# A change to a kernel

A Trainium2 kernel in raw Bass. Each change is traced through the code before it is run; then its result is given, and at the end why.

## The inputs

From the reference program:

~~~python
kernel_name = 'mk_decoder_preln_d2_seqx_r4_7cac3d'
~~~

The reference program's inputs, by name, type and shape:

~~~text
x: float32 [2, 1024, 256]
ctx_1024: float32 [2, 77, 256]
fside_BxSxS2_0: float32 [2, 1024, 77]
L0_attn_in_proj_w: float32 [1024, 256]
L0_attn_conv_w: float32 [512, 1, 4]
L0_attn_conv_b: float32 [512]
L0_attn_x_proj_w: float32 [48, 512]
L0_attn_dt_proj_w: float32 [512, 16]
L0_attn_dt_proj_b: float32 [512]
L0_attn_A_log: float32 [512, 16]
L0_attn_D: float32 [512]
L0_attn_out_proj_w: float32 [256, 512]
L0_xattn_Wq: float32 [256, 256]
L0_xattn_bq: float32 [256]
L0_xattn_Wk: float32 [256, 256]
L0_xattn_bk: float32 [256]
L0_xattn_Wv: float32 [256, 256]
L0_xattn_bv: float32 [256]
L0_xattn_Wo: float32 [256, 256]
L0_xattn_bo: float32 [256]
L0_xattn_distance_scaling: float32 []
L0_ffn_wg: float32 [256, 8]
L0_ffn_w1: float32 [8, 256, 1024]
L0_ffn_w2: float32 [8, 1024, 256]
L1_attn_ln1_g: float32 [256]
L1_attn_ln1_b: float32 [256]
L1_attn_ln2_g: float32 [256]
L1_attn_ln2_b: float32 [256]
L1_attn_ln3_g: float32 [256]
L1_attn_ln3_b: float32 [256]
L1_attn_w_pot: float32 [256, 2]
L1_attn_b_pot: float32 [2]
L1_attn_w_bk: float32 [2, 256]
L1_attn_b_bk: float32 [256]
L1_attn_w_qkv: float32 [256, 1536]
L1_attn_b_qkv: float32 [1536]
L1_attn_w_out: float32 [512, 256]
L1_attn_b_out: float32 [256]
L1_attn_w_ff1: float32 [256, 1024]
L1_attn_b_ff1: float32 [1024]
L1_attn_w_ff2: float32 [1024, 256]
L1_attn_b_ff2: float32 [256]
L1_xattn_Wq: float32 [256, 256]
L1_xattn_bq: float32 [256]
L1_xattn_Wk: float32 [256, 256]
L1_xattn_bk: float32 [256]
L1_xattn_Wv: float32 [256, 256]
L1_xattn_bv: float32 [256]
L1_xattn_Wo: float32 [256, 256]
L1_xattn_bo: float32 [256]
L1_ffn_gate_w: float32 [8, 256]
L1_ffn_w1: float32 [8, 1024, 256]
L1_ffn_w2: float32 [8, 256, 1024]
L1_ffn_w3: float32 [8, 1024, 256]
~~~

## The kernel

This version passes the check below. Parts that the changes do not touch are left out, as marked.

~~~python
from contextlib import ExitStack
import concourse.bass as bass
from concourse import mybir
from concourse.bass import ds
ALU = mybir.AluOpType
ACT = mybir.ActivationFunctionType
F32 = mybir.dt.float32
BF16 = mybir.dt.bfloat16
F32R = mybir.dt.float32r
U32 = mybir.dt.uint32
AX_X = mybir.AxisListType.X
P = 128
B, S, D = 2, 1024, 256
T = B * S
NT = T // P
TB = S // P
KD = D // P
# ... lines 18 to 20 left out
        self.eng, self.sem, self.n, self.base, self.k = eng, sem, 0, None, 0
# ... lines 22 to 36 left out
        self.base, self.k, self.per = i * per + self.n, 0, per
    def leave(self, trips):
        assert self.k == self.per, (self.k, self.per)
        self.base, self.n = None, self.n + trips * self.per
class LayerNorm:
    def __init__(self, g, ctx, name, src, dst, dstT, banks, gain=None, bias=None, split=None, stats=None, arrived=None):
        nc = g.nc
        self.g, self.src, self.dst, self.dstT, self.banks = g, src, dst, dstT, banks
        self.gain, self.bias, self.split = gain, bias, split
        sem = g.semaphores(name + "_")
        self.chain, self.var_ready, self.std_ready = sem("chain"), sem("var_ready"), sem("std_ready")
        self.xn_ready, self.tp_ready, self.xt_ready = sem("xn_ready"), sem("tp_ready"), sem("xt_ready")
        self.hi_ready, self.lo_ready = sem("hi_ready"), sem("lo_ready")
        if split:
            self.hi, self.lo = split
        sb = lambda n, s: ctx.enter_context(nc.sbuf_tensor(f"{name}_{n}", s, F32))
# ... lines 53 to 59 left out
        ch = Chain(dve, self.chain)
# ... lines 61 to 80 left out
    def dve_low(self, dve, t):
        dve.wait_ge(self.hi_ready, t + 1)
        n = slice(t * P, (t + 1) * P)
        dve.tensor_tensor(self.lo[:, :, n], self.bank_view(t), self.hi[:, :, n].bitcast(F32), ALU.subtract).then_inc(self.lo_ready, 1)
    def bank_view(self, t):
        return self.banks[t % len(self.banks)][:, 0:D].rearrange("p (k n) -> p k n", k=KD)
    def act(self, act):
        self.act_std(act)
        self.act_transposed(act)
    def act_std(self, act):
        act.wait_ge(self.var_ready, 1)
        act.activation(self.std[:, :], self.mv[:, :, 1], ACT.Sqrt, bias=self.g.eps[:, 0:1]).then_inc(self.std_ready, 1)
    def act_transposed(self, act):
# ... lines 94 to 121 stand in the diff
    return pe.matmul(out, al, bh, start=False, stop=last)
class G:
    def __init__(self, nc):
        self.nc, self.made = nc, []
# ... lines 126 to 139 left out
def same_place(nc, name, shape, dtype):
    with nc.sbuf_tensor(name, shape, dtype) as t:
        return t
def setup(g, ctx, a):
    nc = g.nc
    sb = lambda n, s, dt=F32: ctx.enter_context(nc.sbuf_tensor(n, s, dt))
    g.X = sb("X", [P, NT, D])
    g.XTr = same_place(nc, "XTr", [P, KD, T], F32R)
    g.XT = sb("XT", [P, KD, T])
    g.ident = sb("ident", [P, P])
    g.upper = sb("upper", [P, P])
    g.ones = sb("ones", [P, P])
# ... lines 152 to 154 left out
    g.PS = [g.ps[:, i, :] for i in range(8)]
    const_chain = g.semaphores("s_")("const_chain")
    g.x_loaded = [nc.alloc_semaphore(name=f"x_loaded{j}") for j in range(NT // 4)]
    with nc.Block() as block:
# ... lines 159 to 163 left out
        def _(pool):
# ... lines 165 to 170 left out
            ch.add(pool.affine_select(out=g.ident[:, :], in_=g.ident[:, :], compare_op=ALU.not_equal, fill=1.0,
                                      base=0, pattern=[[-1, P]], channel_multiplier=1))
            ch(pool.affine_select(out=g.upper[:, :], in_=g.ones[:, :], compare_op=ALU.is_ge, fill=0.0,
                                  base=0, pattern=[[1, P]], channel_multiplier=-1))
DI, NS, DC, R = 512, 16, 4, 16
# ... lines 176 to 179 left out
TC = W // P
NU = NS * CI
UR, HR, YR, AR, CR = 2, 8, 8, 6, 2
LAG = 5
# ... lines 184 to 187 left out
def mamba(g, a):
    nc = g.nc
    PS = g.PS
    with ExitStack() as ctx:
        sb = lambda n, s, dt=F32: ctx.enter_context(nc.sbuf_tensor(n, s, dt))
        sem = g.semaphores("m_")
# ... lines 194 to 202 left out
        XN = sb("m_XN", [P, TC, D])
# ... lines 204 to 211 left out
        BT = sb("BT", [P, 2, TC, NS])
        ZT = sb("ZT", [P, TC, DI])
        GD = sb("GD", [P, TC, CI, P])
        CB = sb("CB", [P, CR, 4, W])
# ... lines 216 to 224 left out
        rstd_ready, xn_ready = sem("rstd_ready"), sem("xn_ready")
        ones_ready, diag_ready, na_ready = sem("ones_ready"), sem("diag_ready"), sem("na_ready")
        xt_full, xt_ready = sem("xt_full"), sem("xt_ready")
# ... lines 228 to 230 left out
        xp_full, xp_ready, bt_full, bt_ready = sem("xp_full"), sem("xp_ready"), sem("bt_full"), sem("bt_ready")
# ... lines 232 to 724 left out
NH, HD, SK = 16, 16, 77
HALF = NH // 2
HW = HALF * SK
NCH = -(-HW // P)
# ... lines 729 to 733 left out
def attention(g, a, pre, sparse):
    nc = g.nc
    ps, PS = g.ps, g.PS
    with ExitStack() as ctx:
        sb = lambda n, s, dt=F32: ctx.enter_context(nc.sbuf_tensor(pre + n, s, dt))
        sem = g.semaphores(pre)
# ... lines 740 to 752 left out
        zeros = sb("zeros", [P, NCH * P])
        if sparse:
            SC = sb("SC", [P, NT, NH, SK])
# ... lines 756 to 766 left out
        else:
            LB = sb("LB", [P, NT, SK])
            scaling = sb("scaling", [P, 2])
            SC = sb("SC", [P, 2, NH, SK])
# ... lines 771 to 773 left out
        VD = nc.dram_tensor(pre + "values", (B, 2, NCH * P * P), F32).ap()
        loaded, hm, vz = sem("loaded"), sem("hm"), sem("vz")
        ln = LayerNorm(g, ctx, pre + "ln", g.X, XN, g.XT, PS[0:4], stats=g.x_stats)
# ... lines 777 to 796 left out
        with nc.Block() as block:
# ... lines 798 to 1025 left out
            def _(dve):
# ... lines 1027 to 1038 left out
                if sparse:
# ... lines 1040 to 1045 left out
                    def thresholds(half):
                        n = NT * NH // 2
                        R = slice(half * n, (half + 1) * n)
# ... lines 1049 to 1097 left out
                def add_out(i):
                    row = g.X[:, ds(i, 1), :].rearrange("p a (c n) -> p (a c) n", n=P)
# ... lines 1100 to 1162 left out
E = 8
F = 1024
FC = F // P
CAP = T // E
CB = CAP // P
NTE = NT * E
BIG = float(1 << 20)
class Router:
    def __init__(self, g, ctx, pre):
        nc = g.nc
        self.g = g
        sb = lambda n, s, dt=F32: ctx.enter_context(nc.sbuf_tensor(pre + "r_" + n, s, dt))
        sem = g.semaphores(pre + "r_")
        self.sb = sb
        self.wg = sb("wg", [P, KD, E])
        self.L, self.EX, self.A1, self.A2 = (sb(n, [P, NT, E]) for n in ("L", "EX", "A1", "A2"))
        self.TOT, self.CUM, self.first = (sb(n, [P, E, NT]) for n in ("TOT", "CUM", "first"))
        self.OH = sb("OH", [P, NT, E])
        self.PL = sb("PL", [P, NT, E])
        self.e8 = sb("e8", [P, E])
        self.logits_ready, self.exp_in, self.exp_out = sem("logits_ready"), sem("exp_in"), sem("exp_out")
        self.oh_ready, self.count_ready, self.const = sem("oh_ready"), sem("count_ready"), sem("const")
    def pool(self, pool):
        pool.iota(self.e8[:, :], pattern=[[1, E]], base=-E, channel_multiplier=0,
                  allow_small_or_imprecise_dtypes=True).then_inc(self.const, 1)
        pool.memset(self.first[:, :, :], 1.0).then_inc(self.const, 1)
        pool.wait_ge(self.const, 2)
# ... lines 1190 to 1200 stand in the diff
        pe.matmul(self.g.PS[5][:, 0:NTE], self.g.upper[:, :], oh, start=True, stop=True)
        pe.matmul(self.g.PS[6][:, 0:NTE], self.g.ones[:, :], oh, start=True, stop=True).then_inc(self.count_ready, 1)
    def wide(self, x):
        return x.unsqueeze(2).to_broadcast([P, NT, E])
    def row(self, x):
        return x.unsqueeze(1).to_broadcast([P, NT, E])
    def dve_first(self, dve, ch, best, onehot, low):
        ch(dve.tensor_tensor(self.A1[:, :, :], best, self.row(self.e8[:, :]), ALU.mult))
        ch(dve.tensor_reduce(low, self.A1[:, :, :], AX_X, ALU.min))
        ch(dve.tensor_tensor(onehot, self.row(self.e8[:, :]), self.wide(low), ALU.is_equal))
    def dve_places(self, dve, ch):
        dve.sem_inc(self.oh_ready, 1)
        dve.wait_ge(self.count_ready, 1)
        dve.wait_ge(self.const, 3)
        flat = lambda x: x[:, :, :].rearrange("p e t -> p (e t)")
        ch(dve.tensor_copy(self.TOT[:, :, :], self.g.PS[6][:, 0:NTE].rearrange("p (t e) -> p e t", e=E)))
        ch(dve.tensor_tensor_scan(flat(self.CUM), flat(self.first), flat(self.TOT), 0.0, ALU.mult, ALU.add))
        ch(dve.tensor_tensor(self.TOT[:, :, :], self.CUM[:, :, :], self.TOT[:, :, :], ALU.subtract))
        ch(dve.tensor_tensor(self.PL[:, :, :], self.g.PS[5][:, 0:NTE].rearrange("p (t e) -> p t e", e=E),
                             self.TOT[:, :, :].rearrange("p e t -> p t e"), ALU.add))
        ch(dve.tensor_scalar(self.PL[:, :, :], self.PL[:, :, :], 1.0, None, ALU.subtract))
def ffn0(g, a):
    nc, PS = g.nc, g.PS
    with ExitStack() as ctx:
        sb = lambda n, s, dt=F32: ctx.enter_context(nc.sbuf_tensor("f0_" + n, s, dt))
        sem = g.semaphores("f0_")
        WR = 2
        w1, w2 = sb("w1", [P, WR, KD, F]), sb("w2", [P, WR, FC, D])
        XN = sb("XN", [P, NT, D])
        rt = Router(g, ctx, "f0_")
        gate, low, loc, slot, keep, gk, t1 = (sb(n, [P, NT]) for n in ("gate", "low", "loc", "slot", "keep", "gk", "t1"))
        put, get = sb("put", [P, NT], U32), sb("get", [P, NT], U32)
        zeros = sb("zeros", [P, 2 * D])
        DI = sb("DI", [P, 2, CB, D])
        DIT = sb("DIT", [P, 2, 2, KD, CAP], F32R)
# ... lines 1236 to 1238 left out
        EO = sb("EO", [P, 2, CB, D])
        rows_in = nc.dram_tensor("f0_rows_in", (E * CAP, D), F32).ap()
        rows_out = nc.dram_tensor("f0_rows_out", (E * CAP, D), F32).ap()
        ln = LayerNorm(g, ctx, "f0_ln", g.X, XN, g.XT, PS[0:4], stats=g.x_stats)
        chain, wg_loaded = sem("chain"), sem("wg_loaded")
        w_loaded = [sem(f"w_loaded{i}") for i in range(WR)]
        zeroed, cleared = sem("zeroed"), sem("cleared")
        slots_ready, scattered = sem("slots_ready"), sem("scattered")
        di_loaded = [sem(f"di_loaded{i}") for i in range(2)]
        dtp_ready, dit_ready = sem("dtp_ready"), sem("dit_ready")
        h_ready, ht_ready, eo_ready, eo_copied = sem("h_ready"), sem("ht_ready"), sem("eo_ready"), sem("eo_copied")
        stored = [sem(f"stored{i}") for i in range(2)]
        gathered = [sem(f"gathered{i}") for i in range(NT // 4)]
        wh_ready, wl_ready, ditl_ready, hth_ready = sem("wh_ready"), sem("wl_ready"), sem("ditl_ready"), sem("hth_ready")
        added = sem("added")
        with nc.Block() as block:
# ... lines 1255 to 1372 left out
            def _(dve):
# ... lines 1374 to 1377 left out
                lg = PS[4][:, 0:NTE].rearrange("p (t e) -> p t e", e=E)
# ... lines 1379 to 1396 left out
                for e in range(E):
                    for s in range(CB):
                        dve.wait_ge(dit_ready, CB * e + s + 1)
                        rows = slice(s * P, (s + 1) * P)
                        dve.tensor_tensor(DIT[:, 1, e % 2, :, rows], PS[s][:, 0:D].rearrange("p (k n) -> p k n", k=KD),
                                          DIT[:, 0, e % 2, :, rows].bitcast(F32), ALU.subtract).then_inc(ditl_ready, 1)
# ... lines 1403 to 1406 left out
                for t in range(NT):
                    if t % 4 == 0:
                        dve.wait_ge(gathered[t // 4], 16 * 4)
                    dve.scalar_tensor_tensor(g.X[:, t, :], XN[:, t, :], gk[:, t:t + 1], g.X[:, t, :], ALU.mult, ALU.add).then_inc(added, 1)
                    g.keep_stats(dve, g.stats, g.X, added, t)
# ... lines 1412 to 1417 stand in the diff
    with ExitStack() as ctx:
        sb = lambda n, s, dt=F32: ctx.enter_context(nc.sbuf_tensor("f1_" + n, s, dt))
        sem = g.semaphores("f1_")
        WSZ = 2 * KD * F + FC * D
        PART = WSZ // 3
        W = sb("W", [P, 4 * WSZ], F32R)
# ... lines 1424 to 1453 stand in the diff
        stored = [sem(f"stored{i}") for i in range(2)]
        gathered = [sem(f"gathered{i}") for i in range(NT // 4)]
        hi_ready, lo_ready, ditl_ready, htl_ready = sem("hi_ready"), sem("lo_ready"), sem("ditl_ready"), sem("htl_ready")
        added, room_free, out_stored = sem("added"), sem("room_free"), sem("out_stored")
        WPARTS = ("f1_w1", "f1_w3", "f1_w2")
        def high_part(p):
            at = (p // 3 % 2) * 2 * WSZ + p % 3 * PART
            return W[:, at:at + PART]
        def low_part(p):
            at = (p // 3 % 2) * 2 * WSZ + WSZ + p % 3 * PART
            return W[:, at:at + PART]
        with nc.Block() as block:
            @block.sync
            def _(sp):
                sp.dma_start(rt.wg[:, :, :], a["f1_wg"]).then_inc(wg_loaded, 16)
# ... lines 1469 to 1493 stand in the diff
                sp.wait_ge(out_stored, 16 * (NT // 4))
            @block.gpsimd
            def _(pool):
# ... lines 1497 to 1502 stand in the diff
                        pool.dma_start(stage[:, p % 3, :], a[WPARTS[p % 3]][p // 3]).then_inc(w_loaded[p % 3], 16)
                def split(e):
                    for q in range(3):
                        p = 3 * e + q
                        hi, lo = high_part(p), low_part(p)
                        if e == 2:
                            pool.wait_ge(w_first[q], 16 * 3)
                        else:
                            pool.wait_ge(w_loaded[q], 16 * (e - 2))
                        pool.tensor_tensor(hi, stage[:, q, :], zeros[:, 0:1].to_broadcast([P, PART]), ALU.add).then_inc(hi_ready, 1)
                        pool.wait_ge(hi_ready, p + 1)
                        pool.tensor_tensor(lo, stage[:, q, :], hi.bitcast(F32), ALU.subtract).then_inc(lo_ready, 1)
# ... lines 1515 to 1527 stand in the diff
                    pool.wait_ge(eo_ready, last + 1)
# ... lines 1529 to 1554 stand in the diff
                    room = pe.value_load(tabi[0:1, 1, k:k + 1], min_val=0, max_val=2 * WSZ)
                    pe.wait_ge(lo_ready, ex * 3 + 2)
                    pe.wait_ge(ditl_ready, k + 1)
                    for w, ready, used in ((0, h1_ready, sg_ready), (1, h3_ready, hh_ready)):
                        if k >= 1:
                            pe.wait_ge(used, k)
                        for hf in range(2):
                            for kd in range(KD):
                                at = room + (w * KD * F + kd * F + hf * 512)
                                ins = products(pe, PS[2 * w + hf][:, :], DIT[:, 0, k % 2, kd, :], DIT[:, 1, k % 2, kd, :],
# ... lines 1565 to 1587 left out
                pe.sem_inc(eo_ready, 1)
                take_rows(0)
                for k in range(MB + 1):
                    if k >= 1:
                        turn(k - 1)
                    if k + 1 < MB:
                        take_rows(k + 1)
                    if k < MB:
                        now = up(k)
                    if k >= 1:
                        down(k - 1, *before)
# ... lines 1599 to 1618 stand in the diff
                            act.wait_ge(htp_ready, 2 * (k - 1) + hf + 1)
                            act.activation(HT[:, 0, (k - 1) % 2, 4 * hf:4 * hf + 4, :], PS[7 if hf else 4][:, :].rearrange("p (c n) -> p c n", c=4),
                                           ACT.Copy).then_inc(ht_ready, 1)
                    if k + 1 < MB:
                        rows(k + 1)
                    if k < MB:
                        act.wait_ge(h1_ready, k + 1)
# ... lines 1626 to 1654 stand in the diff
                    if banned is not None:
                        ch(dve.tensor_tensor(v3(rt.A1), v3(MK), banned, ALU.mult))
                        ch(dve.tensor_tensor(v3(MK), v3(MK), v3(rt.A1), ALU.subtract))
                    dve.wait_ge(rt.exp_out, q + 1)
# ... lines 1659 to 1707 stand in the diff
                            dve.wait_ge(ht_ready, 2 * (k - 1) + hf + 1)
                            dve.tensor_tensor(HT[:, 1, (k - 1) % 2, 4 * hf:4 * hf + 4, :], PS[7 if hf else 4][:, :].rearrange("p (c n) -> p c n", c=4),
                                              HT[:, 0, (k - 1) % 2, 4 * hf:4 * hf + 4, :].bitcast(F32), ALU.subtract).then_inc(htl_ready, 1)
                    if k + 1 < MB:
                        rows_lo(k + 1)
                    if k < MB:
                        dve.wait_ge(sg_ready, k + 1)
# ... lines 1715 to 1722 stand in the diff
                                dve.wait_ge(added, 8 * j + t % 4 + 1)
                            dve.scalar_tensor_tensor(g.X[:, t, :], GR[:, t, q, :], m[:, t:t + 1], g.X[:, t, :], ALU.mult,
                                                     ALU.add).then_inc(added, 1)
CL = 32
NC = S // CL
PAIRS, HDW = 4, 64
ETA, DT_STEP, FLOOR = 0.1, 0.01, 0.1
GS = 8
NG = CL // GS
def mixer1(g, a):
    nc = g.nc
    with ExitStack() as ctx:
        Hrow = ctx.enter_context(nc.sbuf_tensor("Hrow", [P, NT, D], F32))
        x = Scratch(nc)
        XN = ctx.enter_context(nc.sbuf_tensor("h_XN", [P, NT, D], F32))
        w = MixerWeights(g, ctx)
        POT = same_place(nc, "r_POT", [2, T], F32)
        lo = ctx.enter_context(nc.sbuf_tensor("mix_lo", [P, KD, T], F32R))
# ... lines 1741 to 1747 left out
        sb = lambda n, s, dt=F32: ctx.enter_context(g.nc.sbuf_tensor("mix_" + n, s, dt))
# ... lines 1749 to 1769 left out
    for dst, name in names:
# ... lines 1771 to 1780 left out
            self.sp = sb("sp", [P, 5, CL + NT])
# ... lines 1782 to 1795 left out
def mixer_core(g, a, Hrow, XN, x, POT, w, halves):
    nc, PS, ps = g.nc, g.PS, g.ps
    NP = PAIRS
    NQ = 2 * PAIRS * P
    with ExitStack() as ctx:
        sb = lambda n, s, dt=F32: ctx.enter_context(nc.sbuf_tensor("h_" + n, s, dt))
        sem = g.semaphores("h_")
# ... lines 1803 to 1807 left out
        GR = sb("GR", [3, T])
# ... lines 1809 to 1825 left out
        hi, lo = halves
        CH, Dn, DD, nDi, sp, CT, tm, mx, rc = x.CH, x.Dn, x.DD, x.nDi, x.sp, x.CT, x.tm, x.mx, x.rc
# ... lines 1828 to 1833 left out
        xn_ready, tp_ready, xt_ready = sem("xn_ready"), sem("tp_ready"), sem("xt_ready")
        bp_ready, bp_added, pot_scaled, pot_ready, pot_copied = (
            sem(n) for n in ("bp_ready", "bp_added", "pot_scaled", "pot_ready", "pot_copied"))
# ... lines 1837 to 1854 left out
        xr_ready, xr_turned, hi_ready, lo_ready = sem("xr_ready"), sem("xr_turned"), sem("hi_ready"), sem("lo_ready")
# ... lines 1856 to 1904 left out
                def low_first(k):
                    pool.wait_ge(uh_ready, KD)
                    for c in range(2):
                        n = slice(c * 512, (c + 1) * 512)
                        pool.tensor_tensor(w.l1[:, k, n], w.w1[:, k, n], w.h1[:, k, n].bitcast(F32), ALU.subtract).then_inc(ul_ready, 1)
# ... lines 1910 to 2483 left out
    nc, PS = g.nc, g.PS
    with ExitStack() as ctx:
        sb = lambda n, s, dt=F32: ctx.enter_context(nc.sbuf_tensor("g_" + n, s, dt))
        sem = g.semaphores("g_")
        bf1, bf2, h1, l1, h2, l2 = w.bf1, w.bf2, w.h1, w.l1, w.h2, w.l2
        hi, lo = halves
# ... lines 2490 to 2561 left out
def build(nc, a, out, which=range(6)):
    g = G(nc)
    g.out = out
    with ExitStack() as ctx:
        setup(g, ctx, a)
        g.end_stage()
        for stage in [STAGES[w] for w in which]:
# ... lines 2569 to 2572 left out
        with nc.semaphore("stored") as stored, nc.Block() as block:
# ... lines 2574 to 2639 left out
    rows = r.results[0]["out_rows"]
    return np.ascontiguousarray(rows.transpose(1, 0, 2)).reshape(B, S, D)
~~~

## The check

Each version is built for the chip and then run in the instruction-level simulator with its race detector on. The run must end, and the outputs must be finite and agree with the reference within bounds. A version can fail by a data race, a semaphore race, a deadlock, NaN or inf, wrong values, a read of memory that it has not written, or a refusal by the build. The simulator fills memory that was never written with NaN and refuses most reads of bytes that still belong to an earlier tile.

## Change 1, to the kernel above

~~~diff
--- before.py
+++ after.py
@@ -94,28 +94,32 @@
         if self.dstT is None and not self.split:
             return
         for t in range(NT):
-            act.wait_ge(self.tp_ready, t + 1)
-            bank = self.banks[t % len(self.banks)]
-            if self.split:
-                act.activation(self.hi[:, :, t * P:(t + 1) * P], self.bank_view(t), ACT.Copy).then_inc(self.hi_ready, 1)
-                continue
-            if self.gain is None:
-                act.activation(self.dstT[:, :, t * P:(t + 1) * P],
-                               bank[:, 0:D].rearrange("p (k n) -> p k n", k=KD), ACT.Copy).then_inc(self.xt_ready, 1)
-            else:
-                for k in range(KD):
-                    ins = act.activation(self.dstT[:, k, t * P:(t + 1) * P], bank[:, k * P:(k + 1) * P], ACT.Identity,
-                                         bias=self.bias[:, k:k + 1], scale=self.gain[:, k:k + 1])
-                ins.then_inc(self.xt_ready, 1)
+            self.act_tile(act, t)
+    def act_tile(self, act, t):
+        act.wait_ge(self.tp_ready, t + 1)
+        bank = self.banks[t % len(self.banks)]
+        if self.split:
+            act.activation(self.hi[:, :, t * P:(t + 1) * P], self.bank_view(t), ACT.Copy).then_inc(self.hi_ready, 1)
+            return
+        if self.gain is None:
+            act.activation(self.dstT[:, :, t * P:(t + 1) * P],
+                           bank[:, 0:D].rearrange("p (k n) -> p k n", k=KD), ACT.Copy).then_inc(self.xt_ready, 1)
+        else:
+            for k in range(KD):
+                ins = act.activation(self.dstT[:, k, t * P:(t + 1) * P], bank[:, k * P:(k + 1) * P], ACT.Identity,
+                                     bias=self.bias[:, k:k + 1], scale=self.gain[:, k:k + 1])
+            ins.then_inc(self.xt_ready, 1)
     def pe(self, pe):
         for t in range(NT):
-            pe.wait_ge(self.xn_ready, t + 1)
-            if t >= len(self.banks):
-                pe.wait_ge(self.lo_ready if self.split else self.xt_ready, t + 1 - len(self.banks))
-            bank = self.banks[t % len(self.banks)]
-            for k in range(KD):
-                ins = pe.transpose(bank[:, k * P:(k + 1) * P], self.dst[:, t, k * P:(k + 1) * P], self.g.ident[:, :])
-            ins.then_inc(self.tp_ready, 1)
+            self.pe_tile(pe, t)
+    def pe_tile(self, pe, t):
+        pe.wait_ge(self.xn_ready, t + 1)
+        if t >= len(self.banks):
+            pe.wait_ge(self.lo_ready if self.split else self.xt_ready, t + 1 - len(self.banks))
+        bank = self.banks[t % len(self.banks)]
+        for k in range(KD):
+            ins = pe.transpose(bank[:, k * P:(k + 1) * P], self.dst[:, t, k * P:(k + 1) * P], self.g.ident[:, :])
+        ins.then_inc(self.tp_ready, 1)
 def products(pe, out, ah, al, bh, bl, first, last):
     pe.matmul(out, ah, bh, start=first, stop=False)
     pe.matmul(out, ah, bl, start=False, stop=False)
@@ -1190,11 +1194,14 @@
         pool.memset(self.first[:, :, 0:1], 0.0).then_inc(self.const, 1)
     def pe_logits(self, pe, ln):
         for t in range(NT):
-            pe.wait_ge(ln.xt_ready, t + 1)
-            for kd in range(KD):
-                ins = pe.matmul(self.g.PS[4][:, t * E:(t + 1) * E], self.g.XT[:, kd, t * P:(t + 1) * P], self.wg[:, kd, :],
-                                start=(kd == 0), stop=(kd == KD - 1))
-        ins.then_inc(self.logits_ready, 1)
+            self.pe_logits_tile(pe, ln, t)
+    def pe_logits_tile(self, pe, ln, t):
+        pe.wait_ge(ln.xt_ready, t + 1)
+        for kd in range(KD):
+            ins = pe.matmul(self.g.PS[4][:, t * E:(t + 1) * E], self.g.XT[:, kd, t * P:(t + 1) * P], self.wg[:, kd, :],
+                            start=(kd == 0), stop=(kd == KD - 1))
+        if t == NT - 1:
+            ins.then_inc(self.logits_ready, 1)
     def pe_counts(self, pe):
         pe.wait_ge(self.oh_ready, 1)
         oh = self.OH[:, :, :].rearrange("p t e -> p (t e)")
@@ -1412,6 +1419,7 @@
                 g.keep_stats(dve, g.stats, g.X, added, NT)
     g.x_stats = g.stats
 MB = 2 * T // P + E - 1
+KEPT = 16
 def ffn1(g, a):
     nc, PS = g.nc, g.PS
     I32 = mybir.dt.int32
@@ -1424,30 +1432,45 @@
         stage = sb("stage", [P, 3, PART])
         XN = sb("XN", [P, NT, D])
         rt = Router(g, ctx, "f1_")
-        OH1, OH2, AB, MK = (sb(n, [P, NT, E]) for n in ("OH1", "OH2", "AB", "MK"))
+        OH1, OH2, AB, MK, LG = (sb(n, [P, NT, E]) for n in ("OH1", "OH2", "AB", "MK", "LG"))
         m1, m2, low, mult1, mult2, t1 = (sb(n, [P, NT]) for n in ("m1", "m2", "low", "mult1", "mult2", "t1"))
-        idx = [sb(f"idx{i}", [P, NT], U32) for i in range(2)]
+        SL, BK, LW = (sb(n, [P, 2, NT]) for n in ("SL", "BK", "LW"))
+        SLI = sb("SLI", [P, 2, NT], I32)
+        lane, tile_no, pair_no = sb("lane", [P, P]), sb("tile_no", [P, NT]), sb("pair_no", [P, 2])
+        slot_id = sb("slot_id", [P, MB])
+        slot_row = sb("slot_row", [P, MB], I32)
+        slot_out = sb("slot_out", [P, MB], U32)
         nb, start, ends = (sb(n, [P, E]) for n in ("nb", "start", "ends"))
         nbi = sb("nbi", [P, E], I32)
         blk = sb("blk", [P, MB])
         cmp = sb("cmp", [P, MB, E])
         tab = sb("tab", [P, 3, MB + 1])
         tabi = sb("tabi", [P, 3, MB + 1], I32)
-        zeros = sb("zeros", [P, 3 * D])
-        DI = sb("DI", [P, 3, D])
+        zeros = sb("zeros", [P, 2])
+        DI = sb("DI", [P, 4, D])
+        kept = g.XT[:, :, :].rearrange("p k n -> p (k n)").rearrange("p (b d) -> p b d", d=D)
         DIT = sb("DIT", [P, 2, 2, KD, P], F32R)
+        onehots = same_place(nc, "f1_onehots", [P, 2, NT, P + 3 * MB], BF16)
+        AH, EQ, BH = onehots[:, :, :, 0:P], onehots[:, :, :, P:P + MB], onehots[:, :, :, P + MB:P + 3 * MB]
         HT = sb("HT", [P, 2, 2, FC, P], F32R)
         SG, HH = (XN[:, 8 * q:8 * q + 8, :].rearrange("p t d -> p (t d)").rearrange("p (u f) -> p u f", f=F) for q in range(2))
         EO = sb("EO", [P, 2, D])
         GR = W[:, 0:2 * NT * D].bitcast(F32).rearrange("p (t q d) -> p t q d", q=2, d=D)
         rows_in = nc.dram_tensor("f1_rows_in", (MB * P, D), F32).ap()
         rows_out = nc.dram_tensor("f1_rows_out", (MB * P, D), F32).ap()
+        xn_rows = nc.dram_tensor("f1_xn_rows", (T + 1, D), F32).ap()
+        y_rows = nc.dram_tensor("f1_y_rows", (2 * T + 1, D), F32).ap()
         ln = LayerNorm(g, ctx, "f1_ln", g.X, XN, g.XT, PS[0:4], stats=g.x_stats)
         chain, wg_loaded = sem("chain"), sem("wg_loaded")
         w_first, w_loaded = ([sem(f"{n}{i}") for i in range(3)] for n in ("w_first", "w_loaded"))
-        zeroed, cleared, consts = sem("zeroed"), sem("cleared"), sem("consts")
-        slots_ready, scattered = sem("slots_ready"), sem("scattered")
-        di_loaded = [sem(f"di_loaded{i}") for i in range(3)]
+        zeroed, xn_stored, consts = sem("zeroed"), sem("xn_stored"), sem("consts")
+        slots_ready, eq_ready, ah_ready = sem("slots_ready"), sem("eq_ready"), sem("ah_ready")
+        bt_ready, bp_ready = sem("bt_ready"), sem("bp_ready")
+        ids_summed, ids_ready, scattered = sem("ids_summed"), sem("ids_ready"), sem("scattered")
+        first_in = [sem(f"first_in{i}") for i in range(KEPT)]
+        spill_in, spill_out, fetched = ([sem(f"{n}{i}") for i in range(4)] for n in ("spill_in", "spill_out", "fetched"))
+        slot_free = [sem(f"slot_free{i}") for i in range(MB - 2 - 2 * KEPT)]
+        di_loaded = [sem(f"di_loaded{i}") for i in range(4)]
         dtp_ready, dit_ready = sem("dtp_ready"), sem("dit_ready")
         h1_ready, h3_ready, sg_ready, hh_ready = sem("h1_ready"), sem("h3_ready"), sem("sg_ready"), sem("hh_ready")
         htp_ready, ht_ready, eo_ready, eo_copied = sem("htp_ready"), sem("ht_ready"), sem("eo_ready"), sem("eo_copied")
@@ -1469,25 +1492,38 @@
                 for q in range(3):
                     sp.dma_start(stage[:, q, :], a[WPARTS[q]][0]).then_inc(w_first[q], 16)
                 sp.wait_ge(zeroed, 1)
-                for q in range(MB // 3):
-                    sp.dma_start(rows_in[q * 3 * P:(q + 1) * 3 * P, :].rearrange("(p r) d -> p (r d)", r=3),
-                                 zeros[:, :]).then_inc(cleared, 16)
+                sp.dma_start(xn_rows[0:1, :].rearrange("a (p c) -> (a p) c", c=2), zeros[:, :]).then_inc(xn_stored, 16)
+                for j in range(NT // 4):
+                    sp.wait_ge(ln.xn_ready, 4 * (j + 1))
+                    sp.dma_start(xn_rows[1 + 4 * j * P:1 + 4 * (j + 1) * P, :].rearrange("(t p) d -> p t d", p=P),
+                                 XN[:, 4 * j:4 * j + 4, :]).then_inc(xn_stored, 16)
                 for p in range(3, 9):
                     sp.wait_ge(lo_ready, p - 2)
                     sp.dma_start(stage[:, p % 3, :], a[WPARTS[p % 3]][p // 3]).then_inc(w_first[p % 3], 16)
-                sp.wait_ge(scattered, 16 * 2 * NT)
+                for n in range(MB - KEPT):
+                    k = KEPT + n
+                    sp.wait_ge(spill_in[n % 4], 16 * (n // 4 + 1))
+                    sp.dma_start(rows_in[k * P:(k + 1) * P, :], DI[:, n % 4, :]).then_inc(spill_out[n % 4], 16)
                 LAG = 4
-                for k in range(MB + LAG):
+                for n in range(MB - KEPT + LAG):
+                    k = KEPT + n
                     if k < MB:
-                        if k >= 3:
-                            sp.wait_ge(dtp_ready, k - 2)
-                        sp.dma_start(DI[:, k % 3, :], rows_in[k * P:(k + 1) * P, :]).then_inc(di_loaded[k % 3], 16)
-                    if k >= LAG:
-                        o = k - LAG
+                        if n >= 4:
+                            sp.wait_ge(dtp_ready, k - 3)
+                        else:
+                            sp.wait_ge(spill_out[n], 16 * ((MB - KEPT + 3 - n) // 4))
+                        sp.dma_start(DI[:, n % 4, :], rows_in[k * P:(k + 1) * P, :]).then_inc(di_loaded[n % 4], 16)
+                    o = k - LAG
+                    if KEPT <= o < MB - 2:
                         sp.wait_ge(eo_copied, o + 1)
                         sp.dma_start(rows_out[o * P:(o + 1) * P, :], EO[:, o % 2, :]).then_inc(stored[o % 2], 16)
-                for n in range(2):
-                    sp.wait_ge(stored[n], 16 * ((MB + 1 - n) // 2))
+                for free in slot_free:
+                    sp.wait_ge(free, 16)
+                sp.wait_ge(scattered, 16 * (MB - len(slot_free)))
+                for j in range(NT // 4):
+                    sp.dma_start(GR[:, 4 * j:4 * j + 4, :, :],
+                                 y_rows[1 + 8 * j * P:1 + 8 * (j + 1) * P, :].rearrange("(t p q) d -> p t q d", p=P, q=2)).then_inc(
+                        gathered[j], 16)
                 for j in range(NT // 4):
                     sp.wait_ge(added, 8 * (j + 1))
                     sp.dma_start(g.out[:, 4 * j:4 * j + 4, :], g.X[:, 4 * j:4 * j + 4, :]).then_inc(out_stored, 16)
@@ -1497,6 +1533,12 @@
                 pool.memset(zeros[:, :], 0.0).then_inc(zeroed, 1)
                 rt.pool(pool)
                 pool.iota(blk[:, :], pattern=[[1, MB]], base=0, channel_multiplier=0,
+                          allow_small_or_imprecise_dtypes=True).then_inc(consts, 1)
+                pool.iota(lane[:, :], pattern=[[1, P]], base=0, channel_multiplier=0,
+                          allow_small_or_imprecise_dtypes=True).then_inc(consts, 1)
+                pool.iota(tile_no[:, :], pattern=[[1, NT]], base=0, channel_multiplier=0,
+                          allow_small_or_imprecise_dtypes=True).then_inc(consts, 1)
+                pool.iota(pair_no[:, :], pattern=[[1, 2]], base=1, channel_multiplier=2,
                           allow_small_or_imprecise_dtypes=True).then_inc(consts, 1)
                 def load(p):
                     if p < 3 * E:
@@ -1515,13 +1557,16 @@
                         pool.wait_ge(lo_ready, p + 1)
                         load(p + 3)
                 pool.wait_ge(zeroed, 1)
+                pool.wait_ge(xn_stored, 16 * (1 + NT // 4))
+                pool.wait_ge(ids_ready, 1)
+                for k in range(MB):
+                    n = k - KEPT
+                    if n >= 4:
+                        pool.wait_ge(spill_out[n % 4], 16 * (n // 4))
+                    pool.indirect_dma_start(out=kept[:, k, :] if n < 0 else DI[:, n % 4, :], out_offset=None, in_=xn_rows,
+                                            in_offset=bass.IndirectOffsetOnAxis(ap=slot_row[:, k:k + 1].bitcast(U32), axis=0),
+                                            bounds_check=T, oob_is_err=False).then_inc(first_in[k] if n < 0 else spill_in[n % 4], 16)
                 pool.wait_ge(slots_ready, 1)
-                pool.wait_ge(cleared, 16 * (MB // 3))
-                for t in range(NT):
-                    for q in range(2):
-                        pool.indirect_dma_start(out=rows_in, out_offset=bass.IndirectOffsetOnAxis(ap=idx[q][:, t:t + 1], axis=0),
-                                                in_=XN[:, t, :], in_offset=None, bounds_check=MB * P - 1,
-                                                oob_is_err=False).then_inc(scattered, 16)
                 pool.wait_ge(lo_ready, 6)
                 for e in range(2, E):
                     last = pool.value_load(tabi[0:1, 2, e - 2:e - 1], min_val=0, max_val=MB)
@@ -1529,26 +1574,60 @@
                     pool.sem_inc(room_free, 1)
                     pool.wait_ge(room_free, e - 1)
                     split(e)
-                pool.wait_ge(eo_ready, MB + 1)
-                for n in range(2):
-                    pool.wait_ge(stored[n], 16 * ((MB + 1 - n) // 2))
-                for t in range(NT):
-                    for q in range(2):
-                        pool.indirect_dma_start(out=GR[:, t, q, :], out_offset=None, in_=rows_out,
-                                                in_offset=bass.IndirectOffsetOnAxis(ap=idx[q][:, t:t + 1], axis=0),
-                                                bounds_check=MB * P - 1, oob_is_err=False).then_inc(gathered[t // 4], 16)
+                def scatter(k, rows, done):
+                    pool.indirect_dma_start(out=y_rows, out_offset=bass.IndirectOffsetOnAxis(ap=slot_out[:, k:k + 1], axis=0),
+                                            in_=rows, in_offset=None, bounds_check=2 * T, oob_is_err=False).then_inc(done, 16)
+                def fetch_back(n):
+                    if n == 0:
+                        pool.wait_ge(scattered, 16 * KEPT)
+                    if n >= KEPT:
+                        pool.wait_ge(slot_free[n - KEPT], 16)
+                    pool.wait_ge(stored[n % 2], 16 * (n // 2 + 1))
+                    pool.dma_start(kept[:, n % KEPT, :], rows_out[(KEPT + n) * P:(KEPT + n + 1) * P, :]).then_inc(fetched[n % 4], 16)
+                for k in range(KEPT):
+                    pool.wait_ge(eo_copied, k + 1)
+                    scatter(k, kept[:, k, :], scattered)
+                last = MB - 2 - KEPT
+                for i in range(last + 2):
+                    if i < last:
+                        fetch_back(i)
+                    n = i - 2
+                    if n >= 0:
+                        pool.wait_ge(fetched[n % 4], 16 * (n // 4 + 1))
+                        scatter(KEPT + n, kept[:, n % KEPT, :], slot_free[n] if n < len(slot_free) else scattered)
+                for k in range(MB - 2, MB):
+                    pool.wait_ge(eo_copied, k + 1)
+                    scatter(k, EO[:, k % 2, :], scattered)
             @block.tensor
             def _(pe):
-                ln.pe(pe)
-                pe.wait_ge(wg_loaded, 16)
-                rt.pe_logits(pe, ln)
+                for t in range(NT + 2):
+                    if t < NT:
+                        ln.pe_tile(pe, t)
+                    if t == 2:
+                        pe.wait_ge(wg_loaded, 16)
+                    if t >= 2:
+                        rt.pe_logits_tile(pe, ln, t - 2)
                 rt.pe_counts(pe)
+                for q in range(2):
+                    pe.wait_ge(bt_ready, q + 1)
+                    pe.wait_ge(bp_ready, q + 1)
+                    for t in range(NT):
+                        if t % 8 == 0:
+                            pe.wait_ge(ah_ready, 2 * q + t // 8 + 1)
+                        ins = pe.matmul(PS[7][:, 0:2 * MB], AH[:, q, t, :], BH[:, q, t, :], start=(q == 0 and t == 0),
+                                        stop=(q == 1 and t == NT - 1))
+                ins.then_inc(ids_summed, 1)
                 def take_rows(k):
-                    pe.wait_ge(di_loaded[k % 3], 16 * (k // 3 + 1))
+                    n = k - KEPT
+                    if n < 0:
+                        pe.wait_ge(first_in[k], 16)
+                    else:
+                        pe.wait_ge(di_loaded[n % 4], 16 * (n // 4 + 1))
+                    rows = kept[:, k, :] if n < 0 else DI[:, n % 4, :]
                     if k >= 1:
                         pe.wait_ge(ditl_ready, k)
                     for kd in range(KD):
-                        ins = pe.transpose(PS[6][:, kd * P:(kd + 1) * P], DI[:, k % 3, kd * P:(kd + 1) * P], g.ident[:, :])
+                        ins = pe.transpose(PS[6][:, kd * P:(kd + 1) * P], rows[:, kd * P:(kd + 1) * P], g.ident[:, :])
                     ins.then_inc(dtp_ready, 1)
                 def up(k):
                     ex = pe.value_load(tabi[0:1, 0, k:k + 1], min_val=0, max_val=E - 1)
@@ -1599,20 +1678,24 @@
                     before = now
             @block.scalar
             def _(act):
-                def split_high(e):
-                    for q in range(3):
-                        act.wait_ge(w_first[q], 16 * (e + 1))
-                        act.activation(high_part(3 * e + q), stage[:, q, :], ACT.Copy).then_inc(hi_ready, 1)
-                ln.act(act)
-                split_high(0)
+                def split_high(e, q):
+                    act.wait_ge(w_first[q], 16 * (e + 1))
+                    act.activation(high_part(3 * e + q), stage[:, q, :], ACT.Copy).then_inc(hi_ready, 1)
+                ln.act_std(act)
+                for t in range(NT):
+                    ln.act_tile(act, t)
+                    if t in (7, 11, 15):
+                        split_high(0, (7, 11, 15).index(t))
+                act.wait_ge(consts, 4)
                 for q in range(2):
-                    act.wait_ge(rt.exp_in, q + 1)
-                    act.activation(rt.EX[:, :, :], rt.L[:, :, :], ACT.Exp).then_inc(rt.exp_out, 1)
-                split_high(1)
+                    act.wait_ge(eq_ready, q + 1)
+                    act.activation(BH[:, q, :, MB:2 * MB], EQ[:, q, :, :], ACT.Copy, scale=pair_no[:, q:q + 1]).then_inc(bp_ready, 1)
                 def rows(k):
                     act.wait_ge(dtp_ready, k + 1)
                     act.activation(DIT[:, 0, k % 2, :, :], PS[6][:, 0:D].rearrange("p (k n) -> p k n", k=KD), ACT.Copy).then_inc(dit_ready, 1)
                 rows(0)
+                for q in range(3):
+                    split_high(1, q)
                 for k in range(MB + 1):
                     if k >= 1:
                         for hf in range(2):
@@ -1626,29 +1709,94 @@
                         act.activation(SG[:, k % 2, :].rearrange("p (h f) -> p h f", h=2), g.ps[:, 0:2, :], ACT.Silu).then_inc(sg_ready, 1)
                     if k >= 1:
                         act.wait_ge(eo_ready, k + 1)
-                        if k >= 3:
-                            act.wait_ge(stored[(k - 1) % 2], 16 * ((k - 1) // 2))
-                        act.activation(EO[:, (k - 1) % 2, :], PS[5][:, 0:D], ACT.Copy).then_inc(eo_copied, 1)
+                        n = k - 1 - KEPT
+                        if n >= 2:
+                            act.wait_ge(stored[n % 2], 16 * (n // 2))
+                        act.activation(kept[:, k - 1, :] if n < 0 else EO[:, n % 2, :], PS[5][:, 0:D], ACT.Copy).then_inc(eo_copied, 1)
+                    if k in (1, 2):
+                        act.wait_ge(rt.exp_in, k)
+                        act.activation(rt.EX[:, :, :], rt.L[:, :, :], ACT.Exp).then_inc(rt.exp_out, 1)
             @block.vector
             def _(dve):
                 ch = Chain(dve, chain)
                 ln.dve(dve)
+                def low_first(p):
+                    dve.wait_ge(hi_ready, p + 1)
+                    dve.tensor_tensor(low_part(p), stage[:, p % 3, :], high_part(p).bitcast(F32), ALU.subtract).then_inc(lo_ready, 1)
+                low_first(0)
+                low_first(1)
                 dve.wait_ge(rt.const, 3)
                 dve.wait_ge(rt.logits_ready, 1)
                 v3 = lambda x: x[:, :, :]
                 lg = PS[4][:, 0:NTE].rearrange("p (t e) -> p t e", e=E)
-                ch(dve.tensor_copy(v3(rt.PL), lg))
-                ch(dve.tensor_scalar(v3(AB), v3(rt.PL), -1.0, None, ALU.mult))
-                ch(dve.tensor_tensor(v3(AB), v3(AB), v3(rt.PL), ALU.max))
-                ch(dve.tensor_reduce(m1[:, :], v3(rt.PL), AX_X, ALU.max))
+                ch(dve.tensor_copy(v3(LG), lg))
+                ch(dve.tensor_reduce(m1[:, :], v3(LG), AX_X, ALU.max))
+                ch(dve.tensor_tensor(v3(rt.A2), v3(LG), rt.wide(m1[:, :]), ALU.is_equal))
+                rt.dve_first(dve, ch, v3(rt.A2), v3(OH1), low[:, :])
+                ch(dve.scalar_tensor_tensor(v3(rt.A2), v3(OH1), -3.0e38, v3(LG), ALU.mult, ALU.add))
+                ch(dve.tensor_reduce(m2[:, :], v3(rt.A2), AX_X, ALU.max))
+                ch(dve.tensor_tensor(v3(rt.A2), v3(rt.A2), rt.wide(m2[:, :]), ALU.is_equal))
+                rt.dve_first(dve, ch, v3(rt.A2), v3(OH2), low[:, :])
+                ch(dve.tensor_tensor(v3(rt.OH), v3(OH1), v3(OH2), ALU.add))
+                rt.dve_places(dve, ch)
+                ch(dve.tensor_scalar(nbi[:, :], rt.CUM[:, :, NT - 1], float(P - 1), None, ALU.add))
+                ch(dve.tensor_scalar(nbi[:, :], nbi[:, :], 7, None, ALU.arith_shift_right))
+                ch(dve.tensor_copy(nb[:, :], nbi[:, :]))
+                ch(dve.tensor_tensor_scan(ends[:, :], g.ones[:, 0:E], nb[:, :], 0.0, ALU.mult, ALU.add))
+                ch(dve.tensor_tensor(start[:, :], ends[:, :], nb[:, :], ALU.subtract))
+                ch(dve.scalar_tensor_tensor(v3(rt.PL), rt.row(start[:, :]), float(P), v3(rt.PL), ALU.mult, ALU.add))
+                for q, oh in enumerate((OH1, OH2)):
+                    ch(dve.tensor_tensor(v3(rt.A1), v3(rt.PL), v3(oh), ALU.mult))
+                    ch(dve.tensor_reduce(SL[:, q, :], v3(rt.A1), AX_X, ALU.add))
+                ch(dve.tensor_copy(v3(SLI), v3(SL)))
+                ch(dve.tensor_scalar(v3(SLI), v3(SLI), 7, None, ALU.arith_shift_right))
+                ch(dve.tensor_copy(v3(BK), v3(SLI)))
+                ch(dve.scalar_tensor_tensor(v3(LW), v3(BK), -float(P), v3(SL), ALU.mult, ALU.add))
+                dve.wait_ge(consts, 4)
+                for q in range(2):
+                    dve.tensor_tensor(EQ[:, q, :, :], blk[:, :].unsqueeze(1).to_broadcast([P, NT, MB]),
+                                      BK[:, q, :].unsqueeze(2).to_broadcast([P, NT, MB]), ALU.is_equal).then_inc(eq_ready, 1)
+                    dve.wait_ge(eq_ready, q + 1)
+                    dve.tensor_tensor(BH[:, q, :, 0:MB], EQ[:, q, :, :],
+                                      tile_no[:, :].unsqueeze(2).to_broadcast([P, NT, MB]), ALU.mult).then_inc(bt_ready, 1)
+                    for hf in range(2):
+                        ts = slice(8 * hf, 8 * hf + 8)
+                        dve.tensor_tensor(AH[:, q, ts, :], lane[:, :].unsqueeze(1).to_broadcast([P, 8, P]),
+                                          LW[:, q, ts].unsqueeze(2).to_broadcast([P, 8, P]), ALU.is_equal).then_inc(ah_ready, 1)
+                ch(dve.tensor_tensor(cmp[:, :, :], blk[:, :].unsqueeze(2).to_broadcast([P, MB, E]),
+                                     ends[:, :].unsqueeze(1).to_broadcast([P, MB, E]), ALU.is_ge))
+                ch(dve.memset(tab[:, :, :], 0.0))
+                ch(dve.tensor_reduce(tab[:, 0, 0:MB], cmp[:, :, :], AX_X, ALU.add))
+                dve.wait_ge(ids_summed, 1)
+                ch(dve.tensor_copy(slot_id[:, :], PS[7][:, MB:2 * MB]))
+                ch(dve.scalar_tensor_tensor(slot_id[:, :], PS[7][:, 0:MB], float(2 * P), slot_id[:, :], ALU.mult, ALU.add))
+                ch(dve.tensor_scalar(slot_row[:, :], slot_id[:, :], 1.0, None, ALU.add))
+                ch(dve.tensor_scalar(slot_row[:, :], slot_row[:, :], 1, None, ALU.arith_shift_right))
+                dve.tensor_copy(slot_out[:, :], slot_id[:, :]).then_inc(ids_ready, 1)
+                ch(dve.tensor_scalar(tab[:, 0, 0:MB], tab[:, 0, 0:MB], float(E - 1), None, ALU.min))
+                ch(dve.tensor_copy(tabi[:, 0, :], tab[:, 0, :]))
+                ch(dve.tensor_scalar(tabi[:, 1, :], tabi[:, 0, :], 1, None, ALU.bitwise_and))
+                ch(dve.tensor_copy(tab[:, 1, :], tabi[:, 1, :]))
+                ch(dve.tensor_scalar(tab[:, 1, :], tab[:, 1, :], float(2 * WSZ), None, ALU.mult))
+                ch(dve.tensor_copy(tab[:, 2, 0:E], ends[:, :]))
+                ch(dve.tensor_copy(tabi[:, 1:3, :], tab[:, 1:3, :]))
+                dve.sem_inc(slots_ready, 1)
+                low_first(2)
+                def rows_lo(k):
+                    dve.wait_ge(dit_ready, k + 1)
+                    dve.tensor_tensor(DIT[:, 1, k % 2, :, :], PS[6][:, 0:D].rearrange("p (k n) -> p k n", k=KD),
+                                      DIT[:, 0, k % 2, :, :].bitcast(F32), ALU.subtract).then_inc(ditl_ready, 1)
+                rows_lo(0)
+                for p in range(3, 6):
+                    low_first(p)
                 def weight(m, banned, out, q):
                     ch(dve.tensor_tensor(v3(rt.A2), v3(AB), rt.wide(m), ALU.max))
                     if q:
-                        ch(dve.tensor_tensor(v3(rt.L), v3(rt.PL), rt.wide(m), ALU.subtract))
+                        ch(dve.tensor_tensor(v3(rt.L), v3(LG), rt.wide(m), ALU.subtract))
                         ch(dve.tensor_scalar(v3(rt.L), v3(rt.L), 0.0, None, ALU.min))
                         dve.sem_inc(rt.exp_in, 1)
                     else:
-                        dve.tensor_tensor(v3(rt.L), v3(rt.PL), rt.wide(m), ALU.subtract).then_inc(rt.exp_in, 1)
+                        dve.tensor_tensor(v3(rt.L), v3(LG), rt.wide(m), ALU.subtract).then_inc(rt.exp_in, 1)
                         dve.wait_ge(rt.exp_in, 1)
                     ch(dve.scalar_tensor_tensor(v3(rt.A1), v3(rt.A2), 0.02, v3(rt.L), ALU.mult, ALU.add))
                     ch(dve.tensor_scalar(v3(MK), v3(rt.A1), 0.0, None, ALU.is_ge))
@@ -1659,49 +1807,6 @@
                     ch(dve.tensor_tensor(v3(rt.A1), v3(rt.EX), v3(MK), ALU.mult))
                     ch(dve.tensor_reduce(t1[:, :], v3(rt.A1), AX_X, ALU.add))
                     ch(dve.reciprocal(out, t1[:, :]))
-                weight(m1[:, :], None, mult1[:, :], 0)
-                ch(dve.tensor_tensor(v3(rt.A2), v3(rt.PL), rt.wide(m1[:, :]), ALU.is_equal))
-                rt.dve_first(dve, ch, v3(rt.A2), v3(OH1), low[:, :])
-                ch(dve.tensor_scalar(v3(rt.A2), v3(OH1), -3.0e38, None, ALU.mult))
-                ch(dve.tensor_tensor(v3(rt.A2), v3(rt.PL), v3(rt.A2), ALU.add))
-                ch(dve.tensor_reduce(m2[:, :], v3(rt.A2), AX_X, ALU.max))
-                ch(dve.tensor_tensor(v3(rt.A2), v3(rt.A2), rt.wide(m2[:, :]), ALU.is_equal))
-                rt.dve_first(dve, ch, v3(rt.A2), v3(OH2), low[:, :])
-                weight(m2[:, :], v3(OH1), mult2[:, :], 1)
-                ch(dve.tensor_tensor(v3(rt.OH), v3(OH1), v3(OH2), ALU.add))
-                rt.dve_places(dve, ch)
-                ch(dve.tensor_scalar(nbi[:, :], rt.CUM[:, :, NT - 1], float(P - 1), None, ALU.add))
-                ch(dve.tensor_scalar(nbi[:, :], nbi[:, :], 7, None, ALU.arith_shift_right))
-                ch(dve.tensor_copy(nb[:, :], nbi[:, :]))
-                ch(dve.tensor_tensor_scan(ends[:, :], g.ones[:, 0:E], nb[:, :], 0.0, ALU.mult, ALU.add))
-                ch(dve.tensor_tensor(start[:, :], ends[:, :], nb[:, :], ALU.subtract))
-                ch(dve.tensor_scalar(start[:, :], start[:, :], float(P), None, ALU.mult))
-                ch(dve.tensor_tensor(v3(rt.PL), v3(rt.PL), rt.row(start[:, :]), ALU.add))
-                for q, oh in enumerate((OH1, OH2)):
-                    ch(dve.tensor_tensor(v3(rt.A1), v3(rt.PL), v3(oh), ALU.mult))
-                    ch(dve.tensor_reduce(t1[:, :], v3(rt.A1), AX_X, ALU.add))
-                    ch(dve.tensor_copy(idx[q][:, :], t1[:, :]))
-                dve.wait_ge(consts, 1)
-                ch(dve.tensor_tensor(cmp[:, :, :], blk[:, :].unsqueeze(2).to_broadcast([P, MB, E]),
-                                     ends[:, :].unsqueeze(1).to_broadcast([P, MB, E]), ALU.is_ge))
-                ch(dve.memset(tab[:, :, :], 0.0))
-                ch(dve.tensor_reduce(tab[:, 0, 0:MB], cmp[:, :, :], AX_X, ALU.add))
-                ch(dve.tensor_scalar(tab[:, 0, 0:MB], tab[:, 0, 0:MB], float(E - 1), None, ALU.min))
-                ch(dve.tensor_copy(tabi[:, 0, :], tab[:, 0, :]))
-                ch(dve.tensor_scalar(tabi[:, 1, :], tabi[:, 0, :], 1, None, ALU.bitwise_and))
-                ch(dve.tensor_copy(tab[:, 1, :], tabi[:, 1, :]))
-                ch(dve.tensor_scalar(tab[:, 1, :], tab[:, 1, :], float(2 * WSZ), None, ALU.mult))
-                ch(dve.tensor_copy(tab[:, 2, 0:E], ends[:, :]))
-                ch(dve.tensor_copy(tabi[:, 1:3, :], tab[:, 1:3, :]))
-                dve.sem_inc(slots_ready, 1)
-                for p in range(6):
-                    dve.wait_ge(hi_ready, p + 1)
-                    dve.tensor_tensor(low_part(p), stage[:, p % 3, :], high_part(p).bitcast(F32), ALU.subtract).then_inc(lo_ready, 1)
-                def rows_lo(k):
-                    dve.wait_ge(dit_ready, k + 1)
-                    dve.tensor_tensor(DIT[:, 1, k % 2, :, :], PS[6][:, 0:D].rearrange("p (k n) -> p k n", k=KD),
-                                      DIT[:, 0, k % 2, :, :].bitcast(F32), ALU.subtract).then_inc(ditl_ready, 1)
-                rows_lo(0)
                 for k in range(MB + 1):
                     if k >= 1:
                         for hf in range(2):
@@ -1715,8 +1820,14 @@
                         dve.wait_ge(h3_ready, k + 1)
                         dve.tensor_tensor(HH[:, k % 2, :].rearrange("p (h f) -> p h f", h=2), SG[:, k % 2, :].rearrange("p (h f) -> p h f", h=2),
                                           g.ps[:, 2:4, :], ALU.mult).then_inc(hh_ready, 1)
+                    if k == 1:
+                        ch(dve.tensor_scalar(v3(AB), v3(LG), -1.0, None, ALU.mult))
+                        ch(dve.tensor_tensor(v3(AB), v3(AB), v3(LG), ALU.max))
+                        weight(m1[:, :], None, mult1[:, :], 0)
+                    if k == 2:
+                        weight(m2[:, :], v3(OH1), mult2[:, :], 1)
                 for j in range(NT // 4):
-                    dve.wait_ge(gathered[j], 16 * 8)
+                    dve.wait_ge(gathered[j], 16)
                     for q, m in enumerate((mult1, mult2)):
                         for t in range(4 * j, 4 * j + 4):
                             if q:
~~~

### Trace

1. Hunks in diff order.
- LayerNorm: `act_tile` and `pe_tile` split out. Banks PS[0:4]; `tp_ready`, `xt_ready`.
- Router: `pe_logits_tile`, PS[4], `logits_ready` only at t == 15.
- Allocations: `KEPT = 16`, `LG`, `SL/BK/LW/SLI`, `lane/tile_no/pair_no`, `slot_*`, `zeros` cut to 2 columns, `DI` 4 slots, `kept` over `g.XT`, `onehots` over the place of `HT`, DRAM `xn_rows` and `y_rows`, about 40 more semaphores.
- SP: stores XN, spills DI, reloads it, stores EO, loads GR.
- Pool: iotas, 39 gathers, later scatters with `fetch_back`.
- PE: interleaved LN and logits, 32 one-hot matmuls into PS[7], `take_rows` from `kept` or DI.
- ACT: interleaved `split_high`, BH scaling, EO or `kept` output, Exp at k = 1 and 2.
- DVE: routing first, weights deferred to k = 1 and 2, `gathered` waits 16.

2. Sizes. T = 2048, NT = 16, MB = 32 + 7 = 39. `kept` views 2·2048 = 4096 floats as 16 rows of 256, matching KEPT. `onehots` takes 2·16·(128+117)·2 = 15680 bytes; `HT`, allocated next, takes 2·2·8·128·4 = 16384, so it covers it. Other SBUF: added 1024 (DI) + 512 + 384 + 128 + 512 + 64 + 8 + 468 = 3100; removed 128 (idx) + 3064 (zeros) = 3192. Net growth is negative before padding.

3. LN and logits. At t = 4 `pe_tile` waits `xt_ready` ≥ 1, which ACT gives without needing PE beyond tile 0. Logits for t-2 wait `xt_ready` t-1; the last trips t = 16, 17 do logits 14, 15. ACT pauses at t = 7, 11, 15 for `w_first`, whose DMAs SP issues before any wait. Each logits group in PS[4] opens and closes before the next, so clearing bits hurts no open group. No cycle.

4. Does `slot_id` name the right rows? `BK` is slot >> 7, `LW = SL - 128·BK`. The matmul sums `AH[p,q,t,lane]·BH[p,q,t,block]`. Columns 0:39 give t, columns 39:78 give `pair_no` = 1 + q + 2p, at most 256, exact in bf16; t ≤ 15 is exact too. So slot_id = 256t + 2p + q + 1, or 0 when empty. `(slot_id + 1) >> 1` gives 128t + p + 1, or 0. `xn_rows` holds token n at row n + 1 and zeros at row 0. `y_rows` row 2n + q + 1 agrees with `"(t p q) d -> p t q d"` from row 1. Bounds T and 2T fit T+1 and 2T+1 rows. Values close.

5. One-hot synchronisation. DVE: `eq_ready` q+1, then `bt_ready`, then `ah_ready` twice per q. PE waits `2 * q + t // 8 + 1`: 1, 2, 3, 4, exactly the four increments. ACT waits `consts` 4, then `eq_ready`, and its `bp_ready` is waited by PE. ACT and DVE write disjoint columns of BH. Copy takes a per-partition scale, which the engine offers; no bias operand is given. EQ in bf16 times f32 `tile_no` is read with conversion per stream. The first `HT` write follows `htp_ready`, from a later PE instruction, and PE matmuls complete in order.

6. PS[7] is read by DVE after `ids_summed`; its next writer, the turn of HH, needs DVE's `hh_ready`, later in DVE's stream. PS[5] and PS[6] counts are read before `ids_ready`, and `take_rows(0)` needs a gather that waits it. PS[4] is copied to `LG` first. No bank conflict.

7. Are `kept` and XN free? Gathers wait `ids_ready`, after DVE's `logits_ready` wait, so XT is no longer read. Gathers also wait `xn_stored` 16·5 = 80: one zero row and four blocks. SG over XN is written only after `h1_ready`, behind a gather, so the stores have read XN.

8. Old code ran its scatters only after `slots_ready`. Now gathers run earlier. Can PE `value_load(tabi...)` run too soon? `up(0)` comes after `take_rows(1)`, which does `pe.wait_ge(ditl_ready, k)` with 1. That comes from `rows_lo(0)`, placed after `dve.sem_inc(slots_ready, 1)` and the chained tabi writes. Closed.

9. Spill. n = 0..22. Pool at n ≥ 4 waits `spill_out[n % 4]` ≥ 16·(n//4); SP waits `spill_in` 16·(n//4+1). Reload of n = 0..3 waits 16·((26-n)//4) = 6, 6, 6, 5 units; slots 0, 1, 2 carry 6 spills and slot 3 carries 5. All spills are thus done before later reloads. At n = 4, k = 20, `dtp_ready` ≥ 17 says block 16 was transposed. Only one DMA per spill semaphore is outstanding.

10. Start-up cycle? SP reaches spills after `lo_ready` 6. `low_first(0)` and `(1)` precede routing, `(2)` follows it, `(3..5)` follow `rows_lo(0)`. That needs `take_rows(0)`, needing `first_in[0]`, which needs no spill. ACT does `rows(0)` before `split_high(1, q)`, whose loads SP issues at `lo_ready` 1, 2, 3. No cycle. Pool increments hi/lo only after waiting `lo_ready` 6.

11. Steady state. SP at n = 4 waits `eo_copied` 17 for o = 16; PE there needs `take_rows(18)`, loaded as n = 2. At general k, the block needed is k-2, already issued. ACT writes EO for n = 21 after `stored[1]` 160: odd stores 1..19 are ten. n = 22 needs 176: even stores 0..20 are eleven. The last two blocks stay in EO and are scattered from `EO[:, k % 2, :]`, parity equal since KEPT is even.

12. Scatters. `fetch_back(0)` waits `scattered` 256, all 16 kept scatters. Last = 21; `slot_free` has 5; fetches 16..20 wait frees 0..4, scattered at i = 2..6. `fetched` has at most three in flight on four semaphores. Final count: 16 + 16 + 2 = 34 = 39 - 5. SP's GR load follows all, hence PE's last read of W and Pool's waited splits.

13. Empty slots scatter to row 0 of `y_rows`, several in one DMA and in several unordered DMAs. The Trainium skill says a repeated index leaves one writer's data. Row 0 is never read, as GR starts at row 1. Whether the detector resolves such rows is unshown; it remains the residual risk.

14. Weights. DVE at k = 1 raises `exp_in` after HH(1). ACT reaches Exp after `eo_ready` 2, for which PE needs only work DVE has finished. At k = 2 the same holds; `exp_out` and `exp_in` order reuse of `L` and `EX`. `AB` is made before use and `LG` keeps the raw logits that `PL` no longer holds. `gathered[j]` gets one DMA, 16.

15. Weighing: counts, aliases and arithmetic close. The riskiest new access is PE's read of `tabi`, closed by `pe.wait_ge(ditl_ready, k)`; the open doubt is the shared dummy row in `y_rows`. The forecast is a pass.

Verdict before the run: it passes the check (chance of passing: 77 in 100).

### Result

The version failed with a data race.

~~~text
RaceCondition: Single-core race (core 0)
WRITE(f1_y_rows) without proper synchronization with prior op WRITE(f1_y_rows) that updates f1_scattered to 144, but this WRITE only waited on f1_scattered >= 0 since its last clear or decrement (225 increments before that are not counted). Both are SDMA packets (numbered per (queue, engine) ring, over the whole run, in the order their producers registered them): prior is packets on SWDGE queue 0 (qPoolDynamic) engines 0,1,2,3,4,5,6,7,8,9,10,11,12,13,14,15 (#94 on engine 0); current is packets on SWDGE queue 0 (qPoolDynamic) engines 1,2,3,4,5,6,7,8,9,10,11,12,13,14,15 (#97 on engine 0): the tw [cut]
Prior Instruction I-17137 :  PL DMACopy out=[dt.float32@f1_y_rows_set:[[256, 4097], [1, 256]]] in=[dt.float32@XT_set+2048:[[4096, 128], [1, 256]], dt.uint32@f1_slot_out_set+8:[[39, 128], [1, 1]], R[Pool_val_4096_17135]] queue=qPoolDynamic mode=Copy oob_is_err=False cce_op=AluOpType.bypass single_packet=False ant_dge_precooked=False  update:S[f1_scattered]+=16
Current Instruction I-17149 :  PL DMACopy out=[dt.float32@f1_y_rows_set:[[256, 4097], [1, 256]]] in=[dt.float32@XT_set+2816:[[4096, 128], [1, 256]], dt.uint32@f1_slot_out_set+11:[[39, 128], [1, 1]], R[Pool_val_4096_17147]] queue=qPoolDynamic mode=Copy oob_is_err=False cce_op=AluOpType.bypass single_packet=False ant_dge_precooked=False  update:S[f1_scattered]+=16
~~~

## Trying a fix

Step 13 found it: empty slots share row 0 of `f1_y_rows`. Input offsets 2048 and 2816 are `kept` blocks 8 and 11; 144 = 16·9 ends block 8's scatter, and block 11 waits on none of it. Both have padding. Such indices must exceed 2T and be skipped.

~~~diff
--- before.py
+++ after.py
@@ -1773,5 +1773,6 @@
                 ch(dve.tensor_scalar(slot_row[:, :], slot_id[:, :], 1.0, None, ALU.add))
                 ch(dve.tensor_scalar(slot_row[:, :], slot_row[:, :], 1, None, ALU.arith_shift_right))
-                dve.tensor_copy(slot_out[:, :], slot_id[:, :]).then_inc(ids_ready, 1)
+                ch(dve.tensor_scalar(slot_out[:, :], slot_id[:, :], 0.0, None, ALU.is_equal))
+                dve.scalar_tensor_tensor(slot_out[:, :], slot_out[:, :], BIG, slot_id[:, :], ALU.mult, ALU.add).then_inc(ids_ready, 1)
                 ch(dve.tensor_scalar(tab[:, 0, 0:MB], tab[:, 0, 0:MB], float(E - 1), None, ALU.min))
                 ch(dve.tensor_copy(tabi[:, 0, :], tab[:, 0, :]))
~~~

Empty slots now hold 1048576, above `bounds_check=2 * T`, and `oob_is_err=False` should skip them; the 4096 real rows stay distinct and cover all that GR reads. Row 0 stays unwritten and unread. No tile, semaphore or wait count changes. The risks are the integer scratch use of `slot_out`, the completion counts of wholly skipped blocks and a later race that this one hid. A pass is likely. Chance of passing: 84 in 100.

The patched version passed the check.

The run confirms that sending empty slots past `bounds_check=2 * T` passes the check; the patched version was not run on a chip. The patch cures the fault by removing the shared destination: 1048576 exceeds 4096, so those lanes write nothing. No wait is added between scatters, and they stay as unordered as the change made them. The patch adds one chained vector operation before `ids_ready`, so DVE's chain count does rise by one, against the sentence above that no wait count changes. No other printed scatter needs mending.

## Why change 1 failed

Nothing orders DMAs across the 16 engines, and the order a kernel author has between two DMAs' writes is the completion semaphore: so the Trainium skill's DMA page. Writes of two scatters to one row therefore need either a wait or an explicit Pool drain between them, or no shared row. Before the change each scatter took its indices from `idx`, one distinct slot per routed token, so no padding lane was a source. The change scatters whole blocks, padding included.

A chip would not be harmed by this pair (not run): the GR load starts at row 1, so nothing reads row 0. Only the checker objects.

The trace in hindsight. Step 13 found the place, then left the matter at "Whether the detector resolves such rows is unshown" and leaned on row 0 never being read. That argument concerns the values on a chip. The check fails on two writes to the same DRAM that nothing orders, whether or not the bytes are read later.

Step 12 counted `scattered` correctly to 34 scatters, each adding 16, but looked only at the buffers being reused and at the final load, not at one scatter's destination against the next. Step 15 then ranked the `tabi` read, which step 8 had closed, above the one doubt still open. The patched version leaves the counts of steps 2, 9, 11 and 12 as they were, and they hold on recount.

To carry over. When a change sends padding lanes of several indirect scatters to one dummy row, treat each pair of scatters with no completion wait or explicit Pool drain between them as a write-write race for the checker, even if that row is never read. Judge harm on the chip separately, by who reads the row.
